# A change to a kernel

A Trainium2 kernel in raw Bass. Each change is traced through the code before it is run; then its result is given, and at the end why.

## The inputs

From the reference program:

~~~python
kernel_name = 'mk_adaln_attn_ffn_d1_seqx_r8_65ba74'
~~~

The reference program's inputs, by name, type and shape:

~~~text
x: float32 [4, 256, 256]
fside_BxSxS_0: float32 [4, 256, 256]
cond_512: float32 [4, 64]
L0_cond_w: float32 [256]
L0_cond_u: float32 [256]
L0_attn_Wq: float32 [256, 2048]
L0_attn_Wk: float32 [256, 512]
L0_attn_Wv: float32 [256, 512]
L0_attn_Wg: float32 [2048, 4]
L0_attn_Wd: float32 [512, 4]
L0_attn_Wo: float32 [2048, 256]
L0_cond2_w: float32 [256]
L0_cond2_u: float32 [256]
L0_ffn_gate_weight: float32 [64, 256]
L0_ffn_gate_up_weights: float32 [64, 256, 192]
L0_ffn_down_weights: float32 [64, 96, 256]
~~~

## The kernel

This version passes the check below. Parts that the changes do not touch are left out, as marked.

~~~python
from contextlib import ExitStack
import numpy as np
import concourse.bass as bass
from concourse import mybir
ALU = mybir.AluOpType
ACT = mybir.ActivationFunctionType
AX = mybir.AxisListType
F32 = mybir.dt.float32
F32R = mybir.dt.float32r
# ... lines 10 to 17 stand in the diff
EXP_CAP = 30.0
SIG_CAP = 88.0
BANK = 512
def adaln_attn_ffn(nc, x_t, side_t, cond, wu_t, wq_l, wk_l, wv_l, wq_t, wv_t, wgd_l, wo_l, gw_t, experts, out):
    _, NB, CC, T = side_t.shape
    C = CC * P
    NT = NB * T
    NTB = NT // P
    TB = T // P
    HD = P
    H = wq_l.shape[2] // HD
    KV = wk_l.shape[2] // HD
    G = H // KV
    NE = gw_t.shape[2]
    EW = experts.shape[2]
    I2 = (EW - C) // CC
    I = I2 // 2
    TD = cond.shape[1]
    TOPK = 8
    SCALE = float(HD) ** -0.5
    NU = NB * KV
# ... lines 39 to 59 stand in the diff
            return ctx.enter_context(nc.semaphore(name))
        ps = ctx.enter_context(nc.psum_tensor("ps", [P, 8, BANK], F32))
        o = 0
        def take(n):
            nonlocal o
            r = o
            o += n
            return r
        xT = at("xT", [P, CC, NT], take(8 * KIB))
# ... lines 69 to 81 stand in the diff
        dfac = tiny("dfac", [P, NB])
        ofac = tiny("ofac", [P, NB])
        wu = tiny("wu", [P, 8])
        edec = tiny("edec", [P, 2, 2])
# ... lines 86 to 92 left out
        ge = tiny("ge", [P, TB, KV])
        gs = tiny("gs", [P, TB, KV])
        gb = tiny("gb", [P, TB, KV])
# ... lines 96 to 106 stand in the diff
        eukv = at("eukv", [P, CC, T], take(2 * KIB))
        nf = at("nf", [P, CC, T], take(2 * KIB))
# ... lines 109 to 133 stand in the diff
        bm0 = [at(f"bm0_{i}", [P, KV, P], r2 + 8 * KIB + 2 * KIB * i) for i in range(2)]
        kh = at("kh", [P, KV, T], k0, F32R)
        kl = at("kl", [P, KV, T], k0 + 4 * KIB, F32R)
# ... lines 137 to 153 left out
        zero = at("zero", [P, RW], rows_off[0])
        rows = [at(f"rows{i}", [P, TOPK, RW], off) for i, off in enumerate(rows_off + [r3])]
        assert TOPK * RW * 4 <= 12 * KIB
        h0 = r1 + 6 * KIB
# ... lines 158 to 161 left out
        ones = at("ones", [P, P], h0 + 2 * KIB + 3072)
        ktop = at("ktop", [P, NTB, TOPK], h0 + 2 * KIB + 3584)
        before = at("before", [P, 3, NE], row_off)
        e_base = at("e_base", [P, NE], row_off + 768)
        pair_slot = at("pair_slot", [P, NTB, TOPK], row_off + 1024, U32)
        rtop = at("rtop", [P, TB, TOPK], row_off + 1280)
        rmx = at("rmx", [P, TB], row_off + 1344)
# ... lines 169 to 198 stand in the diff
            sem(n) for n in ("ld_cond", "ld_wu", "ld_gw", "ld_wk", "ld_wv", "ld_wq", "ld_wo"))
        ident_ready = sem("ident_ready")
# ... lines 201 to 208 left out
        dve_seq = sem("dve_seq")
# ... lines 210 to 224 left out
        scores, logits, exps, recips, norms = (sem(n) for n in ("scores", "logits", "exps", "recips", "norms"))
        pt_done, pt_copied = sem("pt_done"), sem("pt_copied")
        ot_done, ot_copied = sem("ot_done"), sem("ot_copied")
        out_done, x_added = sem("out_done"), sem("x_added")
        zeroed = sem("zeroed")
        sig2_ready, h2_full = sem("sig2_ready"), sem("h2_full")
        rt_logits, rt_shift, rt_exp, rt_pick, rt_comb = (
            sem(n) for n in ("rt_logits", "rt_shift", "rt_exp", "rt_pick", "rt_comb"))
        tri_zero, consts_ready, pad_set, ids_set = sem("tri_zero"), sem("consts_ready"), sem("pad_set"), sem("ids_set")
        h2_turned, x2_turned, rows_x, x2_copied = (sem(n) for n in ("h2_turned", "x2_turned", "rows_x", "x2_copied"))
        pos_done, rows_w, counted, cols_ready, cols_turned, rows_ready = (
            sem(n) for n in ("pos_done", "rows_w", "counted", "cols_ready", "cols_turned", "rows_ready"))
        sent = [sem("sent0"), sem("sent1")]
# ... lines 238 to 245 stand in the diff
        scattered = [sem(f"scattered{i}") for i in range(NOUT)]
# ... lines 247 to 278 left out
        turn_bank = lambda t: 4 if t == NTB - 1 else 3
        sent_ahead = lambda t: 16 * TOPK * (t // 2)
# ... lines 281 to 290 stand in the diff
        def _(sp):
# ... lines 292 to 294 left out
            sp.dma_start(cond_b[:], cond.rearrange("(o b) d -> o (b d)", o=1).to_broadcast([P, NB * TD])).then_inc(ld_cond, 16)
# ... lines 296 to 301 left out
            sp.dma_start(wk[:], wk_l).then_inc(ld_wk, 16)
            sp.dma_start(wv[:], wv_l).then_inc(ld_wv, 16)
# ... lines 304 to 308 left out
            for b in range(NB):
# ... lines 310 to 323 left out
                    sp.wait_ge(wq_lo, KV - 1 + b)
# ... lines 325 to 373 stand in the diff
            for i in range(2):
                sp.wait_ge(y_copied, i + 1)
                sp.dma_start(out_t[:, HB + 2 * i:HB + 2 * i + 2], pairs[0][:, HB + 2 * i:HB + 2 * i + 2]).then_inc(stored, 16)
            sp.wait_ge(stored, 48)
        @block.gpsimd
        def _(pool):
            nc.gpsimd.memset(ident[:], 0.0).then_inc(ident_ready, 1)
# ... lines 381 to 387 stand in the diff
            def cond_products(job):
# ... lines 389 to 391 left out
                nc.gpsimd.tensor_tensor(eukv[:], euk[:], vT[:, :, b * T:(b + 1) * T], ALU.mult).then_inc(cond_uv, 1)
            def cond_sums(job):
# ... lines 394 to 396 left out
                nc.gpsimd.tensor_tensor(df[:], df[:], euk[:], ALU.add).then_inc(cond_sum, 1)
                nc.gpsimd.tensor_tensor(nf[:], nf[:], eukv[:], ALU.add).then_inc(cond_sum, 1)
            def masks(b):
                pool.wait_ge(bm_loaded[b % 2], 32 * (b // 2 + 1))
                for m in (bm0[b % 2][:], bm1[b % 2][:, :, P:T]):
                    nc.gpsimd.affine_select(out=m, in_=m, compare_op=ALU.is_ge, fill=BIG, base=0,
                                            pattern=[[0, KV], [-1, P]], channel_multiplier=1).then_inc(bm_ready, 1)
# ... lines 404 to 445 left out
            for u in range(NU):
# ... lines 447 to 459 left out
                if u == KV:
                    pool.wait_ge(x_added, 1)
                    nc.gpsimd.memset(tri[:], 0.0).then_inc(tri_zero, 1)
                    pool.wait_ge(tri_zero, 1)
                    nc.gpsimd.affine_select(out=tri[:], in_=tri[:], compare_op=ALU.is_ge, fill=1.0, base=0,
# ... lines 465 to 470 stand in the diff
                    for r in rows[:2]:
                        nc.gpsimd.memset(r[:, :, C:RW], 0.0).then_inc(pad_set, 1)
                    pool.wait_ge(pad_set, 2)
                for t in sent_in(u):
                    if t == TB * QUICK:
                        send_rows(t, range(TOPK // 2, TOPK))
                    else:
                        number_rows(t)
                        if t == LAST[0] - 1:
# ... lines 480 to 488 stand in the diff
                for i, t in enumerate(LAST):
                    pool.wait_ge(rows_x, t + 1)
                    pool.wait_ge(rows_w, TOPK * LAST[0] + 2 * j + i + 1)
# ... lines 492 to 507 stand in the diff
            def link(ins):
                seq[0] += 1
                ins.then_inc(act_seq, 1)
                act.wait_ge(act_seq, seq[0])
            copy = lambda o_, i_, s=1.0: nc.scalar.activation(o_, i_, ACT.Copy, scale=s)
            def proj_hi_part(j):
# ... lines 514 to 517 left out
                if kind == "Q":
                    p3 = p.rearrange("p (m t) -> p m t", m=2)
                    copy(qh[:, 2 * h:2 * h + 2, :], p3[:, :, P:T], -SCALE)
                    copy(qf[:, 2 * h:2 * h + 2, :], p3[:, :, 0:P], -SCALE).then_inc(proj_hi, 1)
# ... lines 522 to 678 left out
            route_exp(NB - 1)
# ... lines 680 to 705 stand in the diff
        @block.vector
        def _(dve):
            seq = [0]
            def link(ins):
                seq[0] += 1
                ins.then_inc(dve_seq, 1)
                dve.wait_ge(dve_seq, seq[0])
# ... lines 713 to 1000 left out
            def last_hit(m):
# ... lines 1002 to 1005 left out
                V.scalar_tensor_tensor(out=hit[:, m % TOPK, :], in0=key[:, i, :], scalar=ktop[:, n, k:k + 1], in1=rcomb[:, i, :],
                                       op0=ALU.is_equal, op1=ALU.mult, accum_out=rows[row_buf(n)][:, k, C:C + 1]).then_inc(rows_w, 1)
# ... lines 1008 to 1014 left out
            dve.wait_ge(rows_w, TOPK * LAST[0])
            dve.wait_ge(sent[LAST[0] % 2], sent_ahead(LAST[0]))
# ... lines 1017 to 1019 left out
            dve.wait_ge(pt_done, 3 * NU)
# ... lines 1021 to 1080 stand in the diff
            ins.then_inc(y_ready, 1)
        @block.tensor
        def _(pe):
# ... lines 1084 to 1087 left out
            T_ = lambda o_, i_, n=P: nc.tensor.transpose(o_, i_, ident[0:n, 0:n])
# ... lines 1089 to 1306 left out
            nc.tensor.matmul(ps[:, 0, 0:NE], ones[:], before[:, NTB % 3, :], start=True, stop=True).then_inc(counted, 1)
            for k in range(4):
                if k >= 2:
                    pe.wait_ge(x2_copied, k - 1)
# ... lines 1311 to 1356 stand in the diff
                                           start=(r < 0), stop=(r == TOPK - 1))
# ... lines 1358 to 1378 left out
def kernel(**inputs):
    import numpy as _np
# ... lines 1381 to 1387 stand in the diff
    ne, inner, width = dn.shape
    packed = _np.zeros((ne, 128, 2 * gu.shape[2] + width), dn.dtype)
# ... lines 1390 to 1402 left out
~~~

## The check

Each version is built for the chip and then run in the instruction-level simulator with its race detector on. The run must end, and the outputs must be finite and agree with the reference within bounds. A version can fail by a data race, a semaphore race, a deadlock, NaN or inf, wrong values, a read of memory that it has not written, or a refusal by the build. The simulator fills memory that was never written with NaN and refuses most reads of bytes that still belong to an earlier tile.

## Change 1, to the kernel above

~~~diff
--- before.py
+++ after.py
@@ -10,8 +10,12 @@
 U32 = mybir.dt.uint32
 I32 = mybir.dt.int32
 SP_ENGINE = mybir.EngineType.SP
+PE_ENGINE = mybir.EngineType.PE
+ACT_ENGINE = mybir.EngineType.Activation
+DVE_ENGINE = mybir.EngineType.DVE
 P = 128
 KIB = 1024
+SLAB = 219 * KIB + 512
 BIG = float(2.0 ** 100)
 FLT_MIN = float(np.finfo(np.float32).tiny)
 FLT_BIG = 3.0e38
@@ -39,21 +43,25 @@
     RW = C + 4
     CAP = NT
     HALF = NT // 2
-    MORE = (NT * TOPK - NE) // P
-    TILES = NE + MORE
-    NMORE = CAP // P - 1
-    NBUF = 16
+    R = P // 2
+    MORE = P
+    NMORE = CAP // R - 1
+    NROW = 10
+    NCOPY = 4
+    LOADS = 16
+    PER = NE // LOADS
     NOUT = 8
     NPAIR = NT * TOPK
-    assert C == 256 and T == 256 and G == 4 and MORE < P and NTB == 8 and TOPK == 8
+    assert C == 256 and T == 256 and G == 4 and NTB == 8 and TOPK == 8
+    assert NE + (NT * TOPK - NE) // R <= NE + MORE and NE % (2 * LOADS) == 0
     bias_d = nc.dram_tensor("bias_rows", [NB, KV, T], F32, kind="Internal").ap()
     empty_d = nc.dram_tensor("empty_rows", [NB, KV, T], F32, kind="Internal").ap()
     slot_d = nc.dram_tensor("slot_rows", [NE * CAP, RW], F32, kind="Internal").ap()
     pair_d = nc.dram_tensor("pair_rows", [NPAIR, C], F32, kind="Internal").ap()
     with ExitStack() as ctx:
         slab_base = [0]
-        slab = ctx.enter_context(nc.sbuf_tensor("slab", [P, 206 * KIB // 4], F32))
-        base = nc.sbuf_base - 206 * KIB
+        slab = ctx.enter_context(nc.sbuf_tensor("slab", [P, SLAB // 4], F32))
+        base = nc.sbuf_base - SLAB
         def at(name, shape, off, dt=F32):
             return nc.alloc_sbuf_tensor_at(name, shape, dt, offset=base + off)
         def sem(name):
@@ -69,13 +77,13 @@
         vT = at("vT", [P, CC, NT], take(8 * KIB))
         sig = at("sig", [P, CC, NT], take(8 * KIB))
         ident = at("ident", [P, P], take(512))
-        small = take(2 * KIB)
+        small = take(2 * KIB + 256)
         so = [small]
         def tiny(name, shape):
             n = int(np.prod(shape[1:])) * 4
             t = at(name, shape, so[0])
             so[0] += (n + 31) // 32 * 32
-            assert so[0] <= small + 2 * KIB
+            assert so[0] <= small + 2 * KIB + 256
             return t
         tfsum = tiny("tfsum", [P, NB])
         tf = tiny("tf", [P, NB])
@@ -96,11 +104,26 @@
         bneg = tiny("bneg", [P, KV, TB])
         gwT = tiny("gwT", [P, CC, NE])
         iota_p = tiny("iota_p", [P, 1])
-        iota_r = tiny("iota_r", [P, 1])
         dump_p = tiny("dump_p", [P, 1])
         tile_no = tiny("tile_no", [P, 1])
+        upper = tiny("upper", [P, 1])
+        row_in = tiny("row_in", [P, 1])
+        row_back = tiny("row_back", [P, 1])
+        i_off = tiny("i_off", [P, NMORE])
+        t_cols = tiny("t_cols", [P, 3])
         wgd_sb = tiny("wgd_sb", [P, H + KV, KV])
-        cond_off = o
+        w_off = o
+        wqh = at("wqh", [P, CC, H * HD], take(16 * KIB), F32R)
+        wql = at("wql", [P, CC, H * HD], take(16 * KIB), F32R)
+        wk = at("wk", [P, CC, KV * HD], take(4 * KIB))
+        wv = at("wv", [P, CC, KV * HD], take(4 * KIB))
+        hf = at("hf", [P, 2, CC, T], take(4 * KIB))
+        hh = at("hh", [P, 2, CC, T], take(4 * KIB), F32R)
+        hl = at("hl", [P, 2, CC, T], take(4 * KIB), F32R)
+        free_projected = (o - w_off) // (PER * EW * 4)
+        k0 = take(8 * KIB)
+        qoff = take(8 * KIB)
+        free_scored = (o - w_off) // (PER * EW * 4)
         ek = at("ek", [P, CC, T], take(2 * KIB))
         ekv = at("ekv", [P, CC, T], take(2 * KIB))
         euk = at("euk", [P, CC, T], take(2 * KIB))
@@ -109,25 +132,18 @@
         df = at("df", [P, CC, T], take(2 * KIB))
         nb_ = at("nbk", [P, CC, T + 8], take(CC * (T + 8) * 4))
         db_ = at("dbk", [P, CC, T + 8], take(CC * (T + 8) * 4))
-        hf = at("hf", [P, 2, CC, T], take(4 * KIB))
-        hh = at("hh", [P, 2, CC, T], take(4 * KIB), F32R)
-        hl = at("hl", [P, 2, CC, T], take(4 * KIB), F32R)
-        proj_base = o
-        wqh = at("wqh", [P, CC, H * HD], take(16 * KIB), F32R)
-        wql = at("wql", [P, CC, H * HD], take(16 * KIB), F32R)
-        wk = at("wk", [P, CC, KV * HD], take(4 * KIB))
-        wv = at("wv", [P, CC, KV * HD], take(4 * KIB))
-        wo_off = o
+        v01 = take(16 * KIB)
         wo_sb = at("wo_sb", [P, H, C], take(16 * KIB))
-        k0 = take(8 * KIB)
         r2 = take(20 * KIB + 128)
-        v01 = take(16 * KIB)
-        qoff = take(8 * KIB)
         r1 = take(16 * KIB)
+        ei_row, ei_off = (at(n, [P, NE, NMORE], take(NE * NMORE * 4)) for n in ("ei_row", "ei_off"))
+        assert o <= w_off + NE * EW * 4
+        o = w_off + NE * EW * 4
         r3 = take(16 * KIB)
         row_off = take(3 * KIB)
         rows_off = [take(TOPK * RW * 4), r2 + 12 * KIB]
-        assert o <= 206 * KIB, o / KIB
+        spare = take(5 * KIB)
+        assert o <= SLAB, o / KIB
         wT = at("wT", [P, H, C], r2)
         wvT = at("wvT", [P, KV, C], r2 + 16 * KIB)
         bm1 = [at(f"bm1_{i}", [P, KV, T], r2 + 4 * KIB * i) for i in range(2)]
@@ -169,30 +185,33 @@
         rs8 = at("rs8", [P, TB], row_off + 1376)
         ri8 = at("ri8", [P, TB], row_off + 1408)
         cond_b = at("cond_b", [P, NB * TD], k0)
-        o = cond_off
-        i_off = at("i_off", [P, NMORE], take(32))
-        ei_row, t_left, t_num, t_has, t_ord, t_row, t_one = (
-            at(n, [P, NE, NMORE], take(NE * NMORE * 4)) for n in ("ei_row", "t_left", "t_num", "t_has", "t_ord", "t_row", "t_one"))
-        assert o <= proj_base
-        o = proj_base
-        wts = [at(f"wts{i}", [P, EW], take(EW * 4)) for i in range(NBUF)]
-        assert o <= wo_off
-        o = wo_off
-        xrow = [at(f"xrow{i}", [P, RW], take((RW * 4 + 31) // 32 * 32)) for i in range(NBUF)]
-        xg = [at(f"xg{i}", [P, CC, P], take(KIB)) for i in range(3)]
-        sact = [at(f"sact{i}", [P, I], take(I * 4)) for i in range(2)]
-        aact = [at(f"aact{i}", [P, I], take(I * 4)) for i in range(2)]
-        aT = [at(f"aT{i}", [P, P], take(512)) for i in range(2)]
-        eout = [at(f"eout{i}", [P, C], take(KIB)) for i in range(NOUT)]
-        t_cols = at("t_cols", [P, 2], take(32))
-        t_rows = at("t_rows", [P, P], take(512), I32)
-        valid = at("valid", [P, TILES + 1], take(512))
-        to_dump = at("to_dump", [P, TILES + 1], take(512))
-        dest = at("dest", [P, TILES + 1], take(512), U32)
-        assert o <= qoff
-        x2tm = at("x2tm", [P, NTB, C], qoff)
-        assert r1 + 5 * 8 * KIB <= 206 * KIB
-        pairs = [at(f"pairs{r}", [P, NTB, C], 8 * KIB * r if r < 3 else r1 + 8 * KIB * (r - 3)) for r in range(TOPK)]
+        t_left, t_num, t_has, t_ord, t_row, t_one = (
+            at(n, [P, NE, NMORE], off) for n, off in (
+                ("t_left", r2), ("t_num", r2 + NE * NMORE * 4), ("t_has", r2 + 2 * NE * NMORE * 4),
+                ("t_ord", r1), ("t_row", r1 + 12 * KIB), ("t_one", r2)))
+        wts = at("wts", [P, NE * EW], w_off)
+        x2tm = at("x2tm", [P, NTB, C], 8 * KIB)
+        o = 16 * KIB
+        xg = [at(f"xg{i}", [P, 2, CC, P], take(2 * KIB)) for i in range(2)]
+        sact = at("sact", [P, 2, I], take(2 * I * 4))
+        aact = at("aact", [P, 2, I], take(2 * I * 4))
+        aT = at("aT", [P, 2, P], take(KIB))
+        valid = at("valid", [P, (NE + MORE) // 2], take(384))
+        to_dump = at("to_dump", [P, (NE + MORE) // 2], take(384))
+        dest = at("dest", [P, (NE + MORE) // 2], take(384), U32)
+        assert o <= 24 * KIB
+        o = spare
+        t_off = at("t_off", [P, 2, MORE // 2], take(512), I32)
+        t_rows = at("t_rows", [P, MORE], take(512), I32)
+        row_size = (RW * 4 + 31) // 32 * 32
+        xrow = [at(f"xrow{i}", [P, RW], take(row_size) if i < 3 else (i - 3) * row_size) for i in range(NROW)]
+        assert (NROW - 3) * row_size <= 8 * KIB
+        copy_gu = [at(f"copy_gu{i}", [P, CC * I2], r3 + i * CC * I2 * 4) for i in range(NCOPY)]
+        copy_dn = [at(f"copy_dn{i}", [P, C], r3 + NCOPY * CC * I2 * 4 + i * KIB) for i in range(NCOPY)]
+        assert o <= spare + 5 * KIB
+        eout = at("eout", [P, NOUT, C], rows_off[0])
+        eout_first = at("eout_first", [P, 3, C], r3 + 12 * KIB)
+        pairs = [at(f"pairs{r}", [P, NTB, C], w_off + 8 * KIB * r) for r in range(TOPK)]
         ld_side, ld_x = [sem(f"ld_side{b}") for b in range(NB)], sem("ld_x")
         ld_wgd, ld_wvt, ld_wtq = sem("ld_wgd"), sem("ld_wvt"), [sem(f"ld_wtq{i}") for i in range(4)]
         ld_cond, ld_wu, ld_gw, ld_wk, ld_wv, ld_wq, ld_wo = (
@@ -238,8 +257,9 @@
         last_sent = [sem(f"last_sent{j}") for j in range(TOPK)]
         cols_read = sem("cols_read")
         key_made = sem("key_made")
-        wts_ld = [sem(f"wts_ld{i}") for i in range(NBUF)]
-        rows_ld = [sem(f"rows_ld{i}") for i in range(NBUF)]
+        wts_ld = [sem(f"wts_ld{i}") for i in range(LOADS)]
+        rows_ld = [sem(f"rows_ld{i}") for i in range(NROW)]
+        gu_copied, dn_copied = sem("gu_copied"), sem("dn_copied")
         xt_done, xt_copied, gu_done, silu_done, act_ready, at_done, at_copied, dn_done, out_copied, dest_ready = (
             sem(n) for n in ("xt_done", "xt_copied", "gu_done", "silu_done", "act_ready", "at_done", "at_copied", "dn_done",
                              "out_copied", "dest_ready"))
@@ -281,10 +301,23 @@
         LAST = (NTB - 2, NTB - 1)
         row_buf = lambda t: 2 if t == NTB - 1 else t % 2
         last_bank = (2, 5)
-        pair_landing = lambda r, h: 16 * (len(range(2 * r + h, TILES, NBUF)) + 1)
-        COLS_FROM, COLS_AT = 9, 16
         HELD = NE - TOPK
-        SEQ = list(range(HELD)) + list(range(NE, TILES)) + list(range(HELD, NE))
+        FIXED, EXTRA = NE // 2, MORE // 2
+        SEQ = list(range(HELD // 2)) + list(range(FIXED, FIXED + EXTRA)) + list(range(HELD // 2, FIXED))
+        NDBL = len(SEQ)
+        pair_ld = [[wts_ld[2 * r + h] for h in range(2)] for r in range(TOPK)]
+        wts_landing = 16 * (PER // 2)
+        pair_landing = wts_landing + 16
+        GROUPS = [[d] for d in range(TOPK // 2)] + [[d, d + 1] for d in range(TOPK // 2, NDBL, 2)]
+        NG = len(GROUPS)
+        group_of = {d: g for g, ds in enumerate(GROUPS) for d in ds}
+        FIRST_EXTRA = SEQ.index(FIXED)
+        LAST_EXTRA = FIRST_EXTRA + EXTRA - 1
+        SINGLES = TOPK // 2
+        TABLE_AT = SINGLES + 1
+        AHEAD = 8
+        def out_rows(d):
+            return eout_first[:, d] if d < 3 else eout[:, d % NOUT]
         block = ctx.enter_context(nc.Block())
         HB = NTB // 2
         @block.sync
@@ -325,49 +358,66 @@
                 sp.dma_start(emp[b % 2][:].bitcast(F32), row(empty_d, P)).then_inc(em_loaded[b % 2], 16)
                 if b == 0:
                     sp.wait_ge(zeroed, 1)
-                    first_tile = slot_d.rearrange("(e r) c -> r e c", e=NE)[0:P]
-                    sp.dma_start(first_tile, zero[:].unsqueeze(1).to_broadcast([P, NE, RW])).then_inc(zeroed, 16)
-            def load_wts(t, e):
-                if t >= NBUF:
-                    sp.wait_ge(dn_done, t - NBUF + 1)
-                sp.dma_start(wts[t % NBUF][:], experts[e].rearrange("e p n -> p (e n)")).then_inc(wts_ld[t % NBUF], 16)
-            def load_rows(t, r):
-                if t >= NBUF:
-                    sp.wait_ge(act_ready, t - NBUF + 1)
-                    sp.wait_ge(dest_ready, t - NBUF + 1)
-                sp.dma_start(xrow[t % NBUF][:], slot_d[r, :]).then_inc(rows_ld[t % NBUF], 16)
+                    first_rows = slot_d.rearrange("(e r) c -> r e c", e=NE)[0:R]
+                    sp.dma_start(first_rows, zero[0:R].unsqueeze(1).to_broadcast([R, NE, RW])).then_inc(zeroed, 16)
+            def load_kept(i):
+                for e in range(i * PER, (i + 1) * PER, 2):
+                    sp.dma_start(wts[:, e * EW:(e + 2) * EW].rearrange("p (e n) -> p e n", e=2),
+                                 experts[e:e + 2].rearrange("e p n -> p e n")).then_inc(wts_ld[i], 16)
+            def load_rows(d, first):
+                if d >= NROW:
+                    sp.wait_ge(act_ready, group_of[d - NROW] + 1)
+                for h in range(2):
+                    sp.dma_start(xrow[d % NROW][h * R:(h + 1) * R], slot_d[first[h], :]).then_inc(rows_ld[d % NROW], 16)
             sp.wait_ge(proj_done, len(order))
-            for t in range(NBUF):
-                load_wts(t, slice(t, t + 1))
-            for i in range(2):
-                sp.wait_ge(sent[i], sent_ahead(LAST[i]))
-            for s, t in enumerate(SEQ):
-                if t < NE:
-                    if s >= NBUF:
-                        load_wts(s, slice(t, t + 1))
-                    if s < TOPK:
-                        sp.wait_ge(last_sent[s], 16 * len(LAST))
-                    load_rows(s, slice(t * CAP, t * CAP + P))
+            for i in range(free_projected):
+                load_kept(i)
+            sp.wait_ge(scores, 3 * NU)
+            for i in range(free_projected, free_scored):
+                load_kept(i)
+            sp.wait_ge(h2_full, NB)
+            sp.wait_ge(out_done, NB + TB)
+            for i in range(free_scored, free_scored + 2):
+                load_kept(i)
+            sp.wait_ge(sent[0], sent_ahead(LAST[0]))
+            sp.wait_ge(sent[1], sent_ahead(LAST[1]))
+            sp.wait_ge(wts_ld[free_scored + 1], wts_landing)
+            load_kept(free_scored + 2)
+            for k in range(TOPK):
+                sp.wait_ge(last_sent[k], 16 * len(LAST))
+            sp.wait_ge(x2_turned, NTB // 2)
+            next_kept = free_scored + 3
+            base_of = {}
+            for d in range(SINGLES, NDBL):
+                j = SEQ[d]
+                if j < FIXED:
+                    load_rows(d, [slice((2 * j + h) * CAP, (2 * j + h) * CAP + R) for h in range(2)])
                 else:
-                    if t == NE:
+                    m = j - FIXED
+                    if m == 0:
                         sp.wait_ge(rows_ready, 1)
-                    if (t - NE) % 8 == 0:
-                        n = min(8, TILES - t)
-                        _, first = nc.values_load_multi_w_load_instructions(
-                            t_rows[0:1, t - NE:t - NE + n], engines=[SP_ENGINE], min_val=0, max_val=NE * CAP - P,
+                    if m % AHEAD == 0:
+                        _, r16 = nc.values_load_multi_w_load_instructions(
+                            t_rows[0:1, 2 * m:2 * (m + AHEAD)], engines=[SP_ENGINE], min_val=0, max_val=NE * CAP - R,
                             skip_runtime_bounds_check_because="each is 0 or an expert's base plus at most its row count less one tile")
-                    r = first[(t - NE) % 8]
-                    load_wts(s, bass.ds(r // CAP, 1))
-                    load_rows(s, bass.ds(r, P))
+                        for k in range(AHEAD):
+                            base_of[m + k] = r16[2 * k:2 * k + 2]
+                    load_rows(d, [bass.ds(r, R) for r in base_of[m]])
+                if d % 2 == 1 and next_kept < LOADS:
+                    sp.wait_ge(wts_ld[next_kept - 1], wts_landing)
+                    load_kept(next_kept)
+                    next_kept += 1
+            sp.wait_ge(dn_done, group_of[LAST_EXTRA] + 1)
             for r in range(TOPK):
-                last = TILES - TOPK + r
-                for i in range(NOUT) if r == 0 else [last % NOUT]:
-                    sp.wait_ge(scattered[i], 16 * len(range(i, last + 1, NOUT)))
+                last = NDBL - TOPK // 2 + r // 2
+                if r % 2 == 0:
+                    for i in range(NOUT) if r == 0 else [last % NOUT]:
+                        sp.wait_ge(scattered[i], 16 * len(range(i, last + 1, NOUT)))
                 k = TOPK - 1 - r
                 for h in range(2):
                     sp.dma_start(pairs[r][:, h * HB:(h + 1) * HB],
                                  pair_d[k * NT:(k + 1) * NT].rearrange("(p b) c -> p b c", p=P)[:, h * HB:(h + 1) * HB]
-                                 ).then_inc(wts_ld[2 * r + h], 16)
+                                 ).then_inc(pair_ld[r][h], 16)
             out_t = out.rearrange("b (j p) c -> p (b j) c", p=P)
             sp.wait_ge(y_ready, 1)
             sp.dma_start(out_t[:, 0:HB], x2tm[:, 0:HB]).then_inc(stored, 16)
@@ -381,7 +431,7 @@
             pool.wait_ge(ident_ready, 1)
             nc.gpsimd.affine_select(out=ident[:], in_=ident[:], compare_op=ALU.not_equal, fill=1.0, base=0,
                                     pattern=[[-1, P]], channel_multiplier=1).then_inc(ident_ready, 1)
-            for t_, b_, m_ in ((iota_p, 0, 1), (iota_r, P - 1, -1), (dump_p, NPAIR, 0), (tile_no, 1, 1)):
+            for t_, b_, m_ in ((iota_p, 0, 1), (dump_p, NPAIR, 0), (tile_no, 1, 1)):
                 nc.gpsimd.iota(t_[:], pattern=[[0, 1]], base=b_, channel_multiplier=m_, allow_small_or_imprecise_dtypes=True)
             def f32(a):
                 return a.bitcast(F32)
@@ -465,6 +515,11 @@
                                             pattern=[[-1, P]], channel_multiplier=1)
                     nc.gpsimd.memset(ones[:], 1.0)
                     nc.gpsimd.memset(before[:, 0, :], 0.0)
+                    nc.gpsimd.iota(i_off[:], pattern=[[R, NMORE]], base=R, channel_multiplier=0, allow_small_or_imprecise_dtypes=True)
+                    nc.gpsimd.iota(ei_row[:], pattern=[[CAP, NE], [R, NMORE]], base=0, channel_multiplier=0,
+                                   allow_small_or_imprecise_dtypes=True)
+                    nc.gpsimd.iota(ei_off[:], pattern=[[EW, NE], [0, NMORE]], base=0, channel_multiplier=0,
+                                   allow_small_or_imprecise_dtypes=True)
                     nc.gpsimd.iota(e_base[:], pattern=[[CAP, NE]], base=0, channel_multiplier=0,
                                    allow_small_or_imprecise_dtypes=True).then_inc(consts_ready, 1)
                     pool.wait_ge(zeroed, 17)
@@ -480,9 +535,6 @@
                             number_last_rows(LAST[1])
                         send_rows(t, range(TOPK))
             number_last_rows(LAST[0])
-            pool.wait_ge(x_added, NB)
-            nc.gpsimd.iota(i_off[:], pattern=[[P, NMORE]], base=P, channel_multiplier=0,
-                           allow_small_or_imprecise_dtypes=True).then_inc(consts_ready, 1)
             pool.wait_ge(ids_set, NTB)
             for j in range(TOPK):
                 k = TOPK - 1 - j
@@ -492,16 +544,13 @@
                     nc.gpsimd.indirect_dma_start(
                         out=slot_d, out_offset=bass.IndirectOffsetOnAxis(ap=pair_slot[:, t, k:k + 1], axis=0),
                         in_=rows[row_buf(t)][:, k, :], in_offset=None).then_inc(last_sent[j], 16)
-            nc.gpsimd.iota(ei_row[:], pattern=[[CAP, NE], [P, NMORE]], base=0, channel_multiplier=0,
-                           allow_small_or_imprecise_dtypes=True).then_inc(consts_ready, 1)
-            for t in range(TILES):
-                pool.wait_ge(out_copied, t + 1)
-                pool.wait_ge(dest_ready, t + 1)
-                if t >= NOUT:
-                    pool.wait_ge(scattered[t % NOUT], 16 * (t // NOUT))
+            for d in range(NDBL):
+                pool.wait_ge(out_copied, group_of[d] + 1)
+                if d >= NOUT:
+                    pool.wait_ge(scattered[d % NOUT], 16 * (d // NOUT))
                 nc.gpsimd.indirect_dma_start(
-                    out=pair_d, out_offset=bass.IndirectOffsetOnAxis(ap=dest[:, t:t + 1], axis=0),
-                    in_=eout[t % NOUT][:], in_offset=None, bounds_check=NPAIR - 1, oob_is_err=False).then_inc(scattered[t % NOUT], 16)
+                    out=pair_d, out_offset=bass.IndirectOffsetOnAxis(ap=dest[:, d:d + 1], axis=0),
+                    in_=out_rows(d), in_offset=None, bounds_check=NPAIR - 1, oob_is_err=False).then_inc(scattered[d % NOUT], 16)
         @block.scalar
         def _(act):
             seq = [0]
@@ -680,26 +729,78 @@
             for t in LAST:
                 fill_rows(t)
             load_table(ACT.Silu, 2)
+            def load_first_rows(d):
+                act.wait_ge(last_sent[2 * d], 16 * len(LAST))
+                act.wait_ge(last_sent[2 * d + 1], 16 * len(LAST))
+                for h in range(2):
+                    e = 2 * SEQ[d] + h
+                    nc.scalar.dma_start(xrow[d][h * R:(h + 1) * R], slot_d[e * CAP:e * CAP + R, :]).then_inc(rows_ld[d], 16)
+            def copy_turned(a):
+                n = len(GROUPS[a])
+                act.wait_ge(at_done, a + 1)
+                if a >= 1:
+                    act.wait_ge(dn_done, a)
+                copy(aT[0:I, 0:n, :], ps[0:I, 4, 0:n * P].rearrange("p (k t) -> p k t", k=n)).then_inc(at_copied, 1)
+            def silu(u):
+                n = len(GROUPS[u])
+                act.wait_ge(gu_done, u + 1)
+                if u >= 1:
+                    act.wait_ge(act_ready, u)
+                nc.scalar.activation(sact[:, 0:n, :], ps[:, 2 + u % 2, 0:n * I2].rearrange("p (k i) -> p k i", k=n)[:, :, 0:I],
+                                     ACT.Silu).then_inc(silu_done, 1)
+            def copy_out(a):
+                d, n = GROUPS[a][0], len(GROUPS[a])
+                act.wait_ge(dn_done, a + 1)
+                act.wait_ge(dest_ready, a + 1)
+                for x in GROUPS[a]:
+                    if x >= NOUT:
+                        act.wait_ge(scattered[x % NOUT], 16 * (x // NOUT))
+                if n == 1:
+                    copy(out_rows(d), ps[:, 6 + a % 2, 0:C]).then_inc(out_copied, 1)
+                else:
+                    copy(eout[:, d % NOUT:d % NOUT + n, :], ps[:, 6 + a % 2, 0:n * C].rearrange("p (k c) -> p k c", k=n)
+                         ).then_inc(out_copied, 1)
+            dn_off = {}
+            def copy_down(g):
+                for d in GROUPS[g]:
+                    m = SEQ[d] - FIXED
+                    if m < 0:
+                        continue
+                    if m == 0:
+                        act.wait_ge(rows_ready, 1)
+                        for i in range(LOADS):
+                            act.wait_ge(wts_ld[i], wts_landing)
+                        for i in range(3):
+                            act.wait_ge(scattered[i], 16)
+                    if m % AHEAD == 0:
+                        _, o8 = nc.values_load_multi_w_load_instructions(
+                            t_off[0:1, 1, m:m + AHEAD], engines=[ACT_ENGINE], min_val=0, max_val=(NE - 1) * EW,
+                            skip_runtime_bounds_check_because="each is 0 or an expert's number times the width of its weights")
+                        for k in range(AHEAD):
+                            dn_off[m + k] = o8[k]
+                    if m >= NCOPY:
+                        act.wait_ge(dn_done, group_of[FIRST_EXTRA + m - NCOPY] + 1)
+                    copy(copy_dn[m % NCOPY][0:I], wts[0:I, bass.ds(dn_off[m] + CC * I2, C)]).then_inc(dn_copied, 1)
+            load_first_rows(0)
             for k in range(NTB // 2):
                 act.wait_ge(x2_turned, k + 1)
                 copy(x2tm[:, 2 * k:2 * k + 2, :], ps[:, 6 + k % 2, :].rearrange("p (t c) -> p t c", t=2)).then_inc(x2_copied, 1)
-            for s in range(TILES + 3):
-                u, a, d = s - 1, s - 2, s - 3
-                if 0 <= u < TILES:
-                    act.wait_ge(gu_done, u + 1)
-                    if u >= 2:
-                        act.wait_ge(act_ready, u - 1)
-                    nc.scalar.activation(sact[u % 2][:], ps[:, 2 + u % 2, 0:I], ACT.Silu).then_inc(silu_done, 1)
-                if 0 <= a < TILES:
-                    act.wait_ge(at_done, a + 1)
-                    if a >= 2:
-                        act.wait_ge(dn_done, a - 1)
-                    copy(aT[a % 2][0:I, :], ps[0:I, 4 + a % 2, 0:P]).then_inc(at_copied, 1)
-                if 0 <= d < TILES:
-                    act.wait_ge(dn_done, d + 1)
-                    if d >= NOUT:
-                        act.wait_ge(scattered[d % NOUT], 16 * (d // NOUT))
-                    copy(eout[d % NOUT][:], ps[:, 6 + d % 2, 0:C]).then_inc(out_copied, 1)
+            for g in range(SINGLES):
+                if g:
+                    load_first_rows(g)
+                silu(g)
+                copy_turned(g)
+                copy_out(g)
+            for g in range(SINGLES, NG + 2):
+                u, a = g - 1, g - 2
+                if a >= SINGLES:
+                    copy_turned(a)
+                if SINGLES <= u < NG:
+                    silu(u)
+                if a >= SINGLES:
+                    copy_out(a)
+                if g < NG:
+                    copy_down(g)
             for i in range(2):
                 act.wait_ge(pe_folded, i + 1)
                 copy(pairs[0][:, HB + 2 * i:HB + 2 * i + 2], ps[:, i, :].rearrange("p (b c) -> p b c", b=2)).then_inc(y_copied, 1)
@@ -1021,60 +1122,112 @@
             dve.wait_ge(pad_set, 3)
             for m in range(1, TOPK * len(LAST)):
                 last_hit(m)
-            dve.wait_ge(consts_ready, 2)
+            link(V.tensor_scalar(upper[:], iota_p[:], float(R), float(R), ALU.is_ge, ALU.mult))
+            link(V.tensor_tensor(row_in[:], iota_p[:], upper[:], ALU.subtract))
+            link(V.tensor_scalar(row_back[:], row_in[:], -1.0, float(R - 1), ALU.mult, ALU.add))
             dve.wait_ge(counted, 1)
             cnt = ps[:, 0, 0:NE]
             flat = lambda a: a.rearrange("p e i -> p (e i)")
-            link(V.tensor_scalar(valid[:, 0:NE], cnt, iota_p[:, 0:1], None, ALU.is_gt))
-            link(V.tensor_scalar(to_dump[:, 0:NE], valid[:, 0:NE], 1.0, dump_p[:, 0:1], ALU.is_lt, ALU.mult))
+            part = lambda h: slice(h * R, (h + 1) * R)
+            for h in range(2):
+                ins = V.tensor_scalar(valid[part(h), 0:FIXED], ps[part(h), 0, h:NE:2], row_in[part(h), 0:1], None, ALU.is_gt)
+            link(ins)
+            link(V.tensor_scalar(to_dump[:, 0:FIXED], valid[:, 0:FIXED], 1.0, dump_p[:, 0:1], ALU.is_lt, ALU.mult))
             V.tensor_tensor(t_left[:], cnt.unsqueeze(2).to_broadcast([P, NE, NMORE]),
                             i_off[:].unsqueeze(1).to_broadcast([P, NE, NMORE]), ALU.subtract).then_inc(cols_read, 1)
             dve.wait_ge(cols_read, 1)
             def tile_table(step):
                 if step == 0:
-                    V.tensor_scalar(t_num[:], t_left[:], float(P), None, ALU.min)
+                    V.tensor_scalar(t_num[:], t_left[:], float(R), None, ALU.min)
                     link(V.tensor_scalar(t_has[:], t_left[:], 0.0, None, ALU.is_gt))
                 elif step == 1:
                     V.tensor_tensor_scan(out=flat(t_ord[:]), data0=ones[:, 0:1].to_broadcast([P, NE * NMORE]), data1=flat(t_has[:]),
                                          initial=0.0, op0=ALU.mult, op1=ALU.add)
-                    dve.wait_ge(consts_ready, 3)
                     link(V.tensor_tensor(t_row[:], t_num[:], ei_row[:], ALU.add))
-                elif step == 2:
                     link(V.tensor_tensor(t_ord[:], t_ord[:], t_has[:], ALU.mult))
                 elif step < 5:
-                    of = (t_row, t_num)[step - 3]
+                    of = (t_row, t_num, ei_off)[step - 2]
                     link(V.scalar_tensor_tensor(out=flat(t_one[:]), in0=flat(t_ord[:]), scalar=tile_no[:, 0:1], in1=flat(of[:]),
-                                                op0=ALU.is_equal, op1=ALU.mult, accum_out=t_cols[:, step - 3:step - 2]))
+                                                op0=ALU.is_equal, op1=ALU.mult, accum_out=t_cols[:, step - 2:step - 1]))
                     if step == 4:
                         V.tensor_copy(t_one[:, 0, 0:1], t_cols[:, 0:1]).then_inc(cols_ready, 1)
                 else:
                     dve.wait_ge(cols_turned, 1)
+                    V.tensor_copy(t_off[:], ps[:, 5, 2 * P:3 * P].rearrange("p (m h) -> p h m", h=2))
                     V.tensor_copy(t_rows[:], ps[:, 5, 0:P]).then_inc(rows_ready, 1)
-                    link(V.tensor_scalar(valid[:, NE:TILES], ps[:, 5, P:P + MORE], iota_r[:, 0:1], None, ALU.is_gt))
-                    V.tensor_scalar(to_dump[:, NE:TILES], valid[:, NE:TILES], 1.0, dump_p[:, 0:1], ALU.is_lt, ALU.mult).then_inc(cols_read, 1)
-            for s in range(TILES + 1):
-                u = s - 1
-                if s < TILES:
-                    dve.wait_ge(xt_done, s + 1)
-                    if s >= 3:
-                        dve.wait_ge(gu_done, s - 2)
-                    V.tensor_copy(xg[s % 3][:], ps[:, s % 2, 0:C].rearrange("p (a t) -> p a t", a=CC)).then_inc(xt_copied, 1)
-                    if SEQ[s] == NE:
-                        dve.wait_ge(cols_read, 2)
-                    V.scalar_tensor_tensor(out=dest[:, s:s + 1], in0=xrow[s % NBUF][:, C + 1:C + 2], scalar=valid[:, SEQ[s]:SEQ[s] + 1],
-                                           in1=to_dump[:, SEQ[s]:SEQ[s] + 1], op0=ALU.mult, op1=ALU.add).then_inc(dest_ready, 1)
-                    if s == COLS_AT:
-                        tile_table(5)
-                    elif COLS_FROM <= s < COLS_FROM + 5:
-                        tile_table(s - COLS_FROM)
-                if u >= 0:
-                    dve.wait_ge(silu_done, u + 1)
-                    if u >= 2:
-                        dve.wait_ge(at_done, u - 1)
-                    V.scalar_tensor_tensor(out=aact[u % 2][:], in0=sact[u % 2][:], scalar=xrow[u % NBUF][:, C:C + 1],
-                                           in1=ps[:, 2 + u % 2, I:I2], op0=ALU.mult, op1=ALU.mult).then_inc(act_ready, 1)
+                    for h in range(2):
+                        ins = V.tensor_scalar(valid[part(h), FIXED:FIXED + EXTRA], ps[part(h), 5, P + h:2 * P:2], row_back[part(h), 0:1],
+                                              None, ALU.is_gt)
+                    link(ins)
+                    V.tensor_scalar(to_dump[:, FIXED:FIXED + EXTRA], valid[:, FIXED:FIXED + EXTRA], 1.0, dump_p[:, 0:1], ALU.is_lt,
+                                    ALU.mult).then_inc(cols_read, 1)
+            def copy_turned_rows(g):
+                n = len(GROUPS[g])
+                dve.wait_ge(xt_done, g + 1)
+                if g >= 2:
+                    dve.wait_ge(gu_done, g - 1)
+                V.tensor_copy(xg[g % 2][:, 0:n].rearrange("p k a t -> p (k a t)"), ps[:, g % 2, 0:n * C]).then_inc(xt_copied, 1)
+            def find_rows(g):
+                if GROUPS[g][0] == FIRST_EXTRA:
+                    dve.wait_ge(cols_read, 2)
+                for d in GROUPS[g]:
+                    j = SEQ[d]
+                    ins = V.scalar_tensor_tensor(out=dest[:, d:d + 1], in0=xrow[d % NROW][:, C + 1:C + 2], scalar=valid[:, j:j + 1],
+                                                 in1=to_dump[:, j:j + 1], op0=ALU.mult, op1=ALU.add)
+                ins.then_inc(dest_ready, 1)
+            def weigh(u):
+                dve.wait_ge(silu_done, u + 1)
+                if u >= 1:
+                    dve.wait_ge(at_done, u)
+                for k, d in enumerate(GROUPS[u]):
+                    ins = V.scalar_tensor_tensor(out=aact[:, k, :], in0=sact[:, k, :], scalar=xrow[d % NROW][:, C:C + 1],
+                                                 in1=ps[:, 2 + u % 2, k * I2 + I:(k + 1) * I2], op0=ALU.mult, op1=ALU.mult)
+                ins.then_inc(act_ready, 1)
+            gu_off = {}
+            def copy_gate_up(g):
+                for d in GROUPS[g]:
+                    m = SEQ[d] - FIXED
+                    if m < 0:
+                        continue
+                    if m == 0:
+                        dve.wait_ge(rows_ready, 1)
+                        for i in range(LOADS):
+                            dve.wait_ge(wts_ld[i], wts_landing)
+                    if m % AHEAD == 0:
+                        _, o8 = nc.values_load_multi_w_load_instructions(
+                            t_off[0:1, 1, m:m + AHEAD], engines=[DVE_ENGINE], min_val=0, max_val=(NE - 1) * EW,
+                            skip_runtime_bounds_check_because="each is 0 or an expert's number times the width of its weights")
+                        for k in range(AHEAD):
+                            gu_off[m + k] = o8[k]
+                    if m >= NCOPY:
+                        dve.wait_ge(gu_done, group_of[FIRST_EXTRA + m - NCOPY] + 1)
+                    V.tensor_copy(copy_gu[m % NCOPY][:], wts[:, bass.ds(gu_off[m], CC * I2)]).then_inc(gu_copied, 1)
+            for g in range(SINGLES):
+                copy_turned_rows(g)
+                find_rows(g)
+                weigh(g)
+                if g == 0:
+                    tile_table(0)
+                elif g == 1:
+                    tile_table(1)
+                elif g == 2:
+                    tile_table(2)
+                    tile_table(3)
+                else:
+                    tile_table(4)
+            for g in range(SINGLES, NG + 1):
+                u = g - 1
+                if g < NG:
+                    copy_turned_rows(g)
+                    find_rows(g)
+                if g == TABLE_AT:
+                    tile_table(5)
+                if u >= SINGLES:
+                    weigh(u)
+                if g + 1 < NG:
+                    copy_gate_up(g + 1)
             for r in range(TOPK):
-                dve.wait_ge(wts_ld[2 * r], pair_landing(r, 0))
+                dve.wait_ge(pair_ld[r][0], pair_landing)
                 ins = V.tensor_tensor(x2tm[:, 0:HB], x2tm[:, 0:HB], pairs[r][:, 0:HB], ALU.add)
                 if r + 1 < TOPK:
                     link(ins)
@@ -1311,46 +1464,100 @@
                 turn_tokens(xT, k, x2_turned)
             pe.wait_ge(cols_read, 1)
             pe.wait_ge(x2_copied, NTB // 2)
-            for s in range(TILES + 3):
-                u, a, d = s - 1, s - 2, s - 3
-                if s < TILES:
-                    pe.wait_ge(rows_ld[s % NBUF], 16 * (s // NBUF + 1))
-                    if s >= 2:
-                        pe.wait_ge(xt_copied, s - 1)
+            off_of = {}
+            def turn_rows(g):
+                if g >= 2:
+                    pe.wait_ge(xt_copied, g - 1)
+                for k, d in enumerate(GROUPS[g]):
+                    pe.wait_ge(rows_ld[d % NROW], 32 * (d // NROW + 1))
                     for cc in range(CC):
-                        ins = T_(ps[:, s % 2, cc * P:(cc + 1) * P], xrow[s % NBUF][:, cc * P:(cc + 1) * P])
-                    ins.then_inc(xt_done, 1)
-                if 0 <= u < TILES:
-                    pe.wait_ge(wts_ld[u % NBUF], 16 * (u // NBUF + 1))
-                    pe.wait_ge(xt_copied, u + 1)
-                    if u >= 2:
-                        pe.wait_ge(act_ready, u - 1)
+                        ins = T_(ps[:, g % 2, (k * CC + cc) * P:(k * CC + cc + 1) * P], xrow[d % NROW][:, cc * P:(cc + 1) * P])
+                ins.then_inc(xt_done, 1)
+            def turn_act(a):
+                pe.wait_ge(act_ready, a + 1)
+                if a >= 1:
+                    pe.wait_ge(at_copied, a)
+                for k in range(len(GROUPS[a])):
+                    ins = T_(ps[0:I, 4, k * P:(k + 1) * P], aact[:, k, :])
+                ins.then_inc(at_done, 1)
+            def gate_up(u):
+                for d in GROUPS[u]:
+                    m = SEQ[d] - FIXED
+                    if m == 0:
+                        pe.wait_ge(rows_ready, 1)
+                        for i in range(LOADS):
+                            pe.wait_ge(wts_ld[i], wts_landing)
+                    if 0 <= m and m % AHEAD == 0:
+                        _, o8 = nc.values_load_multi_w_load_instructions(
+                            t_off[0:1, 0, m:m + AHEAD], engines=[PE_ENGINE], min_val=0, max_val=(NE - 1) * EW,
+                            skip_runtime_bounds_check_because="each is 0 or an expert's number times the width of its weights")
+                        for k in range(AHEAD):
+                            off_of[m + k] = o8[k]
+                pe.wait_ge(xt_copied, u + 1)
+                if u >= 2:
+                    pe.wait_ge(act_ready, u - 1)
+                for k, d in enumerate(GROUPS[u]):
+                    j = SEQ[d]
+                    if j < FIXED:
+                        pe.wait_ge(wts_ld[2 * j // PER], wts_landing)
+                    else:
+                        m = j - FIXED
+                        pe.wait_ge(gu_copied, m + 1)
                     for cc in range(CC):
-                        ins = nc.tensor.matmul(ps[:, 2 + u % 2, 0:I2], xg[u % 3][:, cc, :], wts[u % NBUF][:, cc * I2:(cc + 1) * I2],
-                                               start=(cc == 0), stop=(cc == CC - 1))
-                    ins.then_inc(gu_done, 1)
-                if 0 <= a < TILES:
-                    pe.wait_ge(act_ready, a + 1)
-                    if a >= 2:
-                        pe.wait_ge(at_copied, a - 1)
-                    if a == COLS_AT - 1:
-                        pe.wait_ge(cols_read, 2)
-                    T_(ps[0:I, 4 + a % 2, 0:P], aact[a % 2][:]).then_inc(at_done, 1)
-                if s == COLS_AT:
+                        for h in range(2):
+                            if j < FIXED:
+                                w = (2 * j + h) * EW + cc * I2
+                                moving = wts[:, w:w + I2]
+                            elif h == 0:
+                                moving = wts[:, bass.ds(off_of[m] + cc * I2, I2)]
+                            else:
+                                moving = copy_gu[m % NCOPY][:, cc * I2:(cc + 1) * I2]
+                            ins = nc.tensor.matmul(ps[h * R:(h + 1) * R, 2 + u % 2, k * I2:(k + 1) * I2],
+                                                   xg[u % 2][:, k, cc, h * R:(h + 1) * R], moving, start=(cc == 0), stop=(cc == CC - 1))
+                ins.then_inc(gu_done, 1)
+            def down(a):
+                pe.wait_ge(at_copied, a + 1)
+                if a >= 2:
+                    pe.wait_ge(out_copied, a - 1)
+                for k, d in enumerate(GROUPS[a]):
+                    j = SEQ[d]
+                    if j >= FIXED:
+                        m = j - FIXED
+                        pe.wait_ge(dn_copied, m + 1)
+                    for h in range(2):
+                        if j < FIXED:
+                            w = (2 * j + h) * EW + CC * I2
+                            moving = wts[0:I, w:w + C]
+                        elif h == 0:
+                            moving = wts[0:I, bass.ds(off_of[m] + CC * I2, C)]
+                        else:
+                            moving = copy_dn[m % NCOPY][0:I, :]
+                        ins = nc.tensor.matmul(ps[h * R:(h + 1) * R, 6 + a % 2, k * C:(k + 1) * C], aT[0:I, k, h * R:(h + 1) * R], moving,
+                                               start=True, stop=True)
+                ins.then_inc(dn_done, 1)
+            for g in range(SINGLES):
+                turn_rows(g)
+                gate_up(g)
+                turn_act(g)
+                down(g)
+            for g in range(SINGLES, NG + 2):
+                u, a = g - 1, g - 2
+                if g < NG:
+                    turn_rows(g)
+                if a >= SINGLES:
+                    turn_act(a)
+                if g == TABLE_AT:
                     pe.wait_ge(cols_ready, 1)
-                    pe.wait_ge(at_copied, a)
-                    for k in range(2):
+                    for k in range(3):
                         ins = T_(ps[:, 5, k * P:(k + 1) * P], t_cols[:, k:k + 1].to_broadcast([P, P]))
                     ins.then_inc(cols_turned, 1)
-                if 0 <= d < TILES:
-                    pe.wait_ge(at_copied, d + 1)
-                    if d >= 2:
-                        pe.wait_ge(out_copied, d - 1)
-                    nc.tensor.matmul(ps[:, 6 + d % 2, 0:C], aT[d % 2][0:I, :], wts[d % NBUF][0:I, CC * I2:EW],
-                                     start=True, stop=True).then_inc(dn_done, 1)
+                if SINGLES <= u < NG:
+                    gate_up(u)
+                if a >= SINGLES:
+                    down(a)
             for r in range(-1, TOPK):
                 if r >= 0:
-                    pe.wait_ge(wts_ld[2 * r + 1], pair_landing(r, 1))
+                    pe.wait_ge(pair_ld[r][1], pair_landing)
                 for i in range(2):
                     terms = x2tm if r < 0 else pairs[r]
                     ins = nc.tensor.matmul(ps[:, i, :], ident[:], terms[:, HB + 2 * i:HB + 2 * i + 2].rearrange("p b c -> p (b c)"),
@@ -1381,7 +1588,7 @@
     import concourse.bacc as _bacc
     from concourse import mybir as _mybir
     from concourse.bass_utils import run_bass_kernel_spmd as _run
-    nc = _bacc.Bacc("TRN2", target_bir_lowering=False, num_devices=1)
+    nc = _bacc.Bacc("TRN2", target_bir_lowering=False, num_devices=1, dynamic_dma_scratch_size=4096)
     arrays, args = {}, []
     inputs = dict(inputs, **laid_out(_np, inputs))
     gu, dn = inputs["L0_ffn_gate_up_weights"], inputs["L0_ffn_down_weights"]
~~~

### Trace

1. Hunks in order.
- Constants: engine names, SLAB = 219.5 KiB.
- Shape: R = 64, MORE = 128, NMORE = 15, NROW = 10, NCOPY = 4, LOADS = 16, PER = NE/16.
- Layout: w_off region, new tinies; wqh, k0 and qoff moved forward; ei_row and ei_off added.
- Aliases: tables in r2 and r1, wts as one tensor, x2tm over vT, xg/sact/aact/aT/valid/dest over sig, xrow in spare and over xT, copies in r3, eout in rows_off[0].
- Semaphores: rows_ld[10], gu_copied, dn_copied.
- Schedule: SEQ of doubles, GROUPS, pair_ld.
- SP: load_kept, load_rows, pair loads.
- Pool: iotas moved; scatter per double.
- ACT: first rows, grouped copies, copy_down.
- DVE: row_in and row_back, tables, grouped loops, copy_gate_up.
- PE: half-tile matmuls at partitions 0 and 64, t_cols turned into bank 5.
- Host: DMA scratch 4096.

2. Shapes. NT = 1024, NB = 4, TB = 2, CC = 2. wq fills 16 KiB, so H = 16, KV = 4. The old valid array of 512 bytes for TILES + 1 entries fits NE = 64 (64 + 63 + 1 = 128), and the new one fits too: (64+128)/2 = 96 entries = 384 bytes. The old sixteen wts buffers sat in 40 KiB, so EW <= 640.

3. Does the weight region hold what is placed in it? From w_off, in KiB: wqh 16, wql 32, wk 36, wv 40, hf/hh/hl 52, k0 60, qoff 68, six conditional buffers 80, nbk and dbk 84.125, v01 100.125, wo_sb 116.125, r2 136.25, r1 152.25, ei_row and ei_off (2 x 3840 bytes) 159.75. The assertion needs 64*EW*4 >= 159.75 KiB, so EW = 640, I2 = 192, I = 96, and the region is 160 KiB.

4. Total in bytes: 24576 + 512 + 2304 + 163840 + 16384 + 3072 + 8320 + 5120 = 224128, against SLAB = 224768. On trn2 a partition has 229376 bytes; less 4096 of scratch that is 225280, so 512 remain for anything the builder keeps. It fits on the printed numbers. The spare area uses 512 + 512 + 3*1056 = 4192 of 5120.

5. Half-tile matmuls. Outputs start at partition 0 or 64 with 64 columns of xg, a legal column tile. Each half issues cc = 0 with start and then cc = 1, interleaved with the other half. Does one start clear the other's bits? The zero region is bank x written quadrants: quadrants 0-1 and 2-3 are disjoint. For k = 1 the start clears bits of k = 0, whose group is already complete, so its data stay. Closed.

6. PSUM banks: xg turns in 0/1, gate-up in 2/3, aT in 4, table in 5, down in 6/7. Gate-up for u waits act_ready u-1, so bank 2+u%2 was consumed. ACT and DVE on bank 2+u%2: weigh(u) waits silu_done u+1, and silu(u) waits gu_done u+1. Ordered.

7. First rows: ACT loads xrow[0..3]. xrow[3] lies at offset 0, over xT. load_first_rows(3) follows ACT's x2_turned waits up to 4, so the turns have read xT. SP's rows from d = 4 follow `sp.wait_ge(x2_turned, NTB // 2)`. Closed.

8. Kept weights. PER = 4 and EW*4 = 2560 bytes, so load i writes [10i, 10i+10) KiB of the region. free_projected = 52//10 = 5; free_scored = 68//10 = 6. Loads 0-4 follow proj_done, load 5 follows scores, 6-7 follow h2_full and out_done, 8 follows sent. The counts behind scores and out_done are in omitted lines. Then next_kept = 9.

9. Who still uses the higher chunks? t_left and t_one are at r2 = [116.125, 119.875); t_num [119.875, 123.625); t_has [123.625, 127.375); t_ord at r1 = [136.25, 140); t_row [148.25, 152). DVE writes t_left after `counted`, reads it in tile_table(0), after weigh(0), and writes t_one in steps 2 to 4, after weigh(2) and weigh(3).

10. SP's loop by hand. d = 4: rows, no wait since d < NROW. d = 5: rows, wait wts_ld[8], load 9 = [90,100). d = 7: wait wts_ld[9], load 10 = [100,110). d = 9: rows still without act_ready wait, then wait wts_ld[10], load 11 = [110,120). Its second DMA, experts 46 and 47, writes [115,120), which includes all of t_left and t_one and the head of t_num.

11. Does an earlier wait order this after the tables? last_sent comes from Pool after rows_w, which DVE raises in last_hit, before the tables. x2_turned 4 comes from PE after `counted` and x2_copied; PE's `pe.wait_ge(cols_read, 1)` follows those turns rather than preceding them. x2_copied comes from ACT, which waits only on last_sent and x2_turned there. The wts_ld waits concern only SP's own DMAs. None includes cols_read, cols_ready or act_ready. So load 11 is unordered with the write of t_left, its reads in tile_table(0), and t_one's writes in steps 2-4.

12. Do later chunks share it? d = 10 waits act_ready 1, d = 11 waits act_ready 2, then load 12 = [120,130) covers t_has, which tile_table(1) reads after weigh(1) raised 2: unordered. d = 13 waits act_ready 4, then load 13 = [130,140) covers t_ord, read by tile_table(4) after weigh(3) raised 4: unordered. d = 14 and 15 wait act_ready 5, and weigh(4) runs after tile_table(5), so loads 14 and 15 are safe for t_row and ei. An act_ready wait covers all the tables only from 5 onward.

13. Remaining places. copy_gu[m%4] waits gu_done of the group of m-4, and copy_dn waits dn_done alike; copies end at r3 + 10 KiB, below eout_first at 12 KiB. ACT waits scattered[0..2] before writing copies. Pairs overwrite wts after dn_done of the last extra group, and pairs reach 64 KiB, experts 0 to 25, while the held experts 56-63 lie at 140 KiB and above. These close.

14. Weighing: no cycle appears among the printed waits, and the build sum fits. The missing order between SP's load 11 and the DVE tables at r2 exists on every run; only the extent of damage depends on timing. If t_one lands late it also spoils weights of experts 46 and 47, but the detector should meet the unordered SBUF accesses first. The forecast is a data race, with residual doubt about timing-based detection.

Verdict before the run: it fails with a data race (chance of passing: 10 in 100).

### Result

The version failed with a data race.

~~~text
RaceCondition: Single-core race (core 0)
WRITE(wts_158) without proper synchronization with prior op READ(t_left_152) which is DVE instruction #710, but this WRITE is only synchronized with DVE instructions through #698. The current op is SDMA packets on HWDGE queue of SP (qSPDynamicHW) engines 0,1,2,3,4,5,6,7,8,9,10,11,12,13,14,15 (#74 on engine 0).
Prior Instruction I-5275 : DVE TensorScalarPtr out=[dt.float32@t_has_154_set:[[960, 128], [1, 960]]] in=[dt.float32@t_left_152_set:[[960, 128], [1, 960]], 0] op0=AluOpType.is_gt reverse0=False op1=AluOpType.bypass reverse1=False apply_transpose=False is_tensor_scalar_addr=False is_scalar_tensor_tensor=False is_tensor_tensor_scan=False negate_second_output=False  update:S[dve_seq]++1
Current Instruction I-315 :  SP DMACopy out=[dt.float32@wts_158_set+29440:[[40960, 128], [640, 2], [1, 640]]] in=[dt.float32@in_experts_dram_set+3768320:[[640, 128], [81920, 2], [1, 640]]] queue=qSPDynamicHW mode=Copy oob_is_err=True cce_op=AluOpType.bypass single_packet=False ant_dge_precooked=True  update:S[wts_ld11]+=16
~~~

## Trying a fix

Steps 10 to 12 found it: SP's wts_ld11 DMA at element 29440 (46 * 640) overlaps t_left, read by DVE #710; SP knows only #698. Repair: cols_ready before chunks reaching r2. Similarly, ACT's first-row loads lack SP's former sent[1] wait.

~~~diff
--- before.py
+++ after.py
@@ -405,4 +405,6 @@
                     load_rows(d, [bass.ds(r, R) for r in base_of[m]])
                 if d % 2 == 1 and next_kept < LOADS:
+                    if (next_kept + 1) * PER * EW * 4 > r2 - w_off:
+                        sp.wait_ge(cols_ready, 1)
                     sp.wait_ge(wts_ld[next_kept - 1], wts_landing)
                     load_kept(next_kept)
@@ -782,4 +784,5 @@
                         act.wait_ge(dn_done, group_of[FIRST_EXTRA + m - NCOPY] + 1)
                     copy(copy_dn[m % NCOPY][0:I], wts[0:I, bass.ds(dn_off[m] + CC * I2, C)]).then_inc(dn_copied, 1)
+            act.wait_ge(sent[1], sent_ahead(LAST[1]))
             load_first_rows(0)
             for k in range(NTB // 2):
~~~

Loads 11 to 15 now follow cols_ready, raised after the last access to t_left, t_num, t_has, t_ord, t_row and t_one. Groups 0 to 3 need only chunks 0 and 1 and rows already issued, so the wait should close no cycle. The sent[1] count of 384 is one SP already awaits. Later parts, with dynamic weights and the pair loads, have not yet run and could hide a second fault; a pass is likelier than not. Chance of passing: 77 in 100.

The patched version passed the check.

The run confirms the order that `cols_ready` gives; on a chip the patched version was not run. It cures the fault and keeps the layout, but gives up overlap of loads 11 to 13 with the table work, and even load 11's first DMA, [110, 115) KiB, waits. That ACT's loads "lack" the `sent[1]` order was a guess at left-out lines: the failing run did not report it, and no run tested that hunk alone. The rows of groups 1 to 3 need not be "already issued" when SP meets the new wait: ACT issues them in its own loop, behind no wait on loads 11 to 15, so the wait still closes no cycle.

## Why change 1 failed

A buffer reused by another engine or its DMAs needs a wait that covers its last access, read or write; the rule comes from the code and the message. Before the change the tables lay between `cond_off` and `proj_base`, which `assert o <= proj_base` kept apart from `wts`, so no wait was needed. On a chip no printed wait stops the weights from landing over a live table, so wrong tile rows are possible; whether timing hides it was not run.

The trace in hindsight. The forecast was right. Steps 10 and 11 decided it. Step 12's further hazards, load 12 over `t_has` and load 13 over `t_ord`, follow from the printed code but were not reached in the failing run; in the patched version both loads follow `cols_ready`. The failing run settles step 4's doubt about space, since the kernel was built. Step 8 rested on left-out lines for the counts behind `scores` and `out_done`; the patched version keeps those waits and passed.

To carry over. When loads are prefetched into a region that also holds scratch tables, work out each load's byte range and check that the waits before it cover the last access, read or write, to every table that overlaps that range. A wait on the loader's own earlier DMAs does not do so by itself.
